# A change to a kernel

A Trainium2 kernel in Tile for eight cores. Each change is traced through the code before it is run; then its result is given, and at the end why.

## The reference

~~~python
import numpy as np
import jax
import jax.numpy as jnp
def _softmax(x, axis=-1):
    return jax.nn.softmax(x, axis=axis)
def _gelu(x):
    return jax.nn.gelu(x, approximate=True)
def _silu(x):
    return jax.nn.silu(x)
def _sigmoid(x):
    return jax.nn.sigmoid(x)
def _layernorm(x, axis=-1, eps=1e-05):
    m = jnp.mean(x, axis=axis, keepdims=True)
    v = jnp.var(x, axis=axis, keepdims=True)
    return (x - m) / jnp.sqrt(v + eps)
def _scatter_add(tgt, idx, src, axis=0):
    return tgt.at[idx].add(src)
def _segment_sum(src, seg, n):
    return jax.ops.segment_sum(src, seg, n)
kernel_name = 'mk_adj_resnorm_d2_adj_r2_9e34f1'
def setup_float32(seed: int=0):
    np.random.seed(seed)
    _w = jnp.asarray
    def _rec_inputs():
        import jax
        import jax.numpy as jnp
        _gk = jax.random.key(0)
        x = -0.0005207 + 1.001 * jax.random.normal(jax.random.fold_in(_gk, 1), (4096, 256), jnp.float32)
        _w = (1.0 + jnp.arange(4096, dtype=jnp.float32)) ** (-0.5)
        _w = _w / _w.mean()
        _pij = jnp.clip(0.00195312 * _w[:, None] * _w[None, :], 0.0, 1.0)
        _a = jax.random.uniform(jax.random.fold_in(_gk, 2), (4096, 4096)) < _pij
        _af = _a.astype(jnp.float32)
        adj = _af
        return (x, adj)
    x, adj = _rec_inputs()
    def _L0_gnn_setup():
        import jax, jax.numpy as jnp
        import numpy as np
        N = 2048
        INPUT_DIM = 256
        KEY_DIM = 64
        OUT_DIM = 256
        N_HEADS = 8
        IDENTITY_BIAS = 0.01
        MASK_VAL = 1e+16
        def _xavier(key, shape, gain=np.sqrt(2.0)):
            std = gain * np.sqrt(2.0 / (shape[-2] + shape[-1]))
            return jax.random.normal(key, shape, dtype=jnp.float32) * np.float32(std)
        key = jax.random.key(0)
        kx, ka, kk, kq, kv, ko = jax.random.split(key, 6)
        node_matrix = jax.random.normal(kx, (N, INPUT_DIM), dtype=jnp.float32)
        adjacency_matrix = jax.random.bernoulli(ka, 0.01, (N, N)).astype(jnp.float32)
        Wks = _xavier(kk, (N_HEADS, INPUT_DIM, KEY_DIM))
        Wqs = _xavier(kq, (N_HEADS, INPUT_DIM, KEY_DIM))
        Wvs = _xavier(kv, (N_HEADS, INPUT_DIM, KEY_DIM))
        Wo = _xavier(ko, (N_HEADS, KEY_DIM, OUT_DIM))
        return {'node_matrix': node_matrix, 'adjacency_matrix': adjacency_matrix, 'Wks': Wks, 'Wqs': Wqs, 'Wvs': Wvs, 'Wo': Wo}
    _L0_gnn_all = _L0_gnn_setup()
    _L0_gnn_in = {k: v for k, v in _L0_gnn_all.items() if k in ('Wks', 'Wqs', 'Wvs', 'Wo')}
    del _L0_gnn_all
    def _L1_gnn_setup():
        import jax, jax.numpy as jnp
        import numpy as np
        N = 8192
        F_IN = 256
        F_OUT = 256
        key = jax.random.key(0)
        k = jax.random.split(key, 6)
        h = jax.random.normal(k[0], (N, F_IN), dtype=jnp.float32)
        adj = jax.random.uniform(k[1], (N, N), dtype=jnp.float32)
        W_neigh = jax.random.normal(k[2], (F_OUT, F_IN), dtype=jnp.float32) * (1.0 / np.sqrt(F_IN))
        b_neigh = jax.random.normal(k[3], (F_OUT,), dtype=jnp.float32) * 0.01
        W_self = jax.random.normal(k[4], (F_OUT, F_IN), dtype=jnp.float32) * (1.0 / np.sqrt(F_IN))
        b_self = jax.random.normal(k[5], (F_OUT,), dtype=jnp.float32) * 0.01
        return {'h': h, 'adj': adj, 'W_neigh': W_neigh, 'b_neigh': b_neigh, 'W_self': W_self, 'b_self': b_self}
    _L1_gnn_all = _L1_gnn_setup()
    _L1_gnn_in = {k: v for k, v in _L1_gnn_all.items() if k in ('W_neigh', 'b_neigh', 'W_self', 'b_self')}
    del _L1_gnn_all
    return {'x': x, 'adj': adj, 'L0_gnn_Wks': _L0_gnn_in['Wks'], 'L0_gnn_Wqs': _L0_gnn_in['Wqs'], 'L0_gnn_Wvs': _L0_gnn_in['Wvs'], 'L0_gnn_Wo': _L0_gnn_in['Wo'], 'L1_gnn_W_neigh': _L1_gnn_in['W_neigh'], 'L1_gnn_b_neigh': _L1_gnn_in['b_neigh'], 'L1_gnn_W_self': _L1_gnn_in['W_self'], 'L1_gnn_b_self': _L1_gnn_in['b_self']}
def reference_float32(x, adj, L0_gnn_Wks, L0_gnn_Wqs, L0_gnn_Wvs, L0_gnn_Wo, L1_gnn_W_neigh, L1_gnn_b_neigh, L1_gnn_W_self, L1_gnn_b_self):
    import jax
    import jax.numpy as jnp
    def _L0_gnn_ref(node_matrix, adjacency_matrix, Wks, Wqs, Wvs, Wo):
        import jax, jax.numpy as jnp
        import numpy as np
        N = 2048
        INPUT_DIM = 256
        KEY_DIM = 64
        OUT_DIM = 256
        N_HEADS = 8
        IDENTITY_BIAS = 0.01
        MASK_VAL = 1e+16
        def _xavier(key, shape, gain=np.sqrt(2.0)):
            std = gain * np.sqrt(2.0 / (shape[-2] + shape[-1]))
            return jax.random.normal(key, shape, dtype=jnp.float32) * np.float32(std)
        n = node_matrix.shape[0]
        kd = Wks.shape[-1]
        eye = jnp.eye(n, dtype=node_matrix.dtype)
        adj = jnp.maximum(adjacency_matrix, eye)
        q = jnp.einsum('nd,hdk->hnk', node_matrix, Wqs)
        k = jnp.einsum('nd,hdk->hnk', node_matrix, Wks)
        v = jnp.einsum('nd,hdk->hnk', node_matrix, Wvs)
        scores = jnp.einsum('hqk,hmk->hqm', q, k) * kd ** (-0.5)
        scores = scores + IDENTITY_BIAS * eye - MASK_VAL * (1.0 - adj)
        att = jax.nn.softmax(scores, axis=-1)
        return jnp.einsum('hqm,hmk,hko->qo', att, v, Wo)
    def _L1_gnn_ref(h, adj, W_neigh, b_neigh, W_self, b_self):
        import jax, jax.numpy as jnp
        import numpy as np
        N = 8192
        F_IN = 256
        F_OUT = 256
        deg = jnp.sum(adj, axis=1, keepdims=True) + 1e-05
        adj_norm = adj / deg
        h_neigh = adj_norm @ h
        out = h_neigh @ W_neigh.T + b_neigh + h @ W_self.T + b_self
        return jax.nn.relu(out)
    x = _layernorm(x + _L0_gnn_ref(x, adj, L0_gnn_Wks, L0_gnn_Wqs, L0_gnn_Wvs, L0_gnn_Wo), axis=-1)
    x = _layernorm(x + _L1_gnn_ref(x, adj, L1_gnn_W_neigh, L1_gnn_b_neigh, L1_gnn_W_self, L1_gnn_b_self), axis=-1)
    return x
_drawn_inputs = setup_float32
def setup_float32(seed=0):
    import zlib
    import numpy as np
    out = dict(_drawn_inputs(seed))
    spreads = {}
    factors = {'L1_gnn_b_neigh': 8.0, 'L1_gnn_b_self': 8.0}
    for name, (base, spread) in spreads.items():
        noise = np.random.default_rng([zlib.crc32(name.encode()), seed]).standard_normal(out[name].shape)
        drawn = base * np.exp(spread * noise) if base else spread * noise
        out[name] = jnp.asarray(drawn.astype(out[name].dtype))
    for name, factor in factors.items():
        out[name] = (out[name] * factor).astype(out[name].dtype)
    return out
def setup_inputs():
    return {k: jnp.asarray(v).astype(jnp.bfloat16) for k, v in setup_float32(0).items()}
def reference(**inputs):
    out = reference_float32(**{k: v.astype(jnp.float32) for k, v in inputs.items()})
    return jax.tree.map(lambda v: v.astype(jnp.bfloat16), out)
~~~

## The kernel

This version passes the check below.

~~~python
import ml_dtypes
import numpy as np
import concourse.bass as bass
from concourse import mybir
A = mybir.AluOpType
F = mybir.ActivationFunctionType
X = mybir.AxisListType.X
BF = mybir.dt.bfloat16
F32 = mybir.dt.float32
F16 = mybir.dt.float16
U32 = mybir.dt.uint32
TA, TB = 4, 8
P = 128
NI = 4
NH = 8
NT = 32
BIG = 1.0e16
def input_shard_spec():
    return {}
def ap_of(t, offset, pattern):
    return bass.AP(t.tensor if hasattr(t, "tensor") else t, offset, pattern)
def kernel(tc, ins, outs):
    nc = tc.nc
    x, adj = ins["x"], ins["adj"]
    Wk, Wq, Wv, Wo = (ins["L0_gnn_" + n] for n in ("Wks", "Wqs", "Wvs", "Wo"))
    Wn, bn = ins["L1_gnn_W_neigh"], ins["L1_gnn_b_neigh"]
    Ws, bs = ins["L1_gnn_W_self"], ins["L1_gnn_b_self"]
    out = outs[0]
    pid = nc.sync.partition_id()
    bfn = ml_dtypes.bfloat16
    cb = np.zeros((P, 5 * P + 2), np.float32)
    cb[:, 0:P] = np.eye(P)
    kk, mm = np.meshgrid(np.arange(P), np.arange(P), indexing="ij")
    cb[:, P:2 * P] = np.where(kk < mm, 0.0, -1.0)
    cb[:, 2 * P:3 * P] = (np.arange(P) - P)[None, :]
    cb[:, 3 * P:4 * P] = np.eye(P)
    cb[:64, 4 * P] = 1.0
    cb[64:, 4 * P + 1] = 1.0
    cb[:, 4 * P + 2:] = 1.0
    cb_d = nc.inline_tensor(cb.astype(bfn), name="cb_c")
    cf = np.zeros((P, P), np.float32)
    cf[:, 0:32] = (np.arange(32) % TA != 0)[None, :]
    cf[:, 32:64] = (np.arange(32) % TB != 0)[None, :]
    cf[:, 64:P] = np.concatenate([np.eye(64), np.eye(64)], 0)
    cf_d = nc.inline_tensor(cf, name="cf_c")
    nid_d = nc.inline_tensor(np.tile(np.arange(8, dtype=np.float32)[:, None, None], (1, P, 1)), name="nid_c")
    xr = x[:, :].rearrange("(p i c) d -> c p i d", i=NI, c=8)
    adr = adj[:, :].rearrange("(p i c) m -> c p i m", i=NI, c=8)
    from contextlib import ExitStack
    with ExitStack() as es:
        cp = es.enter_context(tc.sbuf_pool(name="consts", bufs=1))
        wp = es.enter_context(tc.sbuf_pool(name="work", bufs=2))
        inner = es.enter_context(ExitStack())
        pp = es.enter_context(tc.psum_pool(name="ps", bufs=2))
        adjp = inner.enter_context(tc.sbuf_pool(name="adjp", bufs=1))
        ohp = inner.enter_context(tc.sbuf_pool(name="ohp", bufs=4))
        ep = inner.enter_context(tc.sbuf_pool(name="ep", bufs=4))
        b01 = cp.tile([P, 1], F32, name="b01")
        nc.vector.memset(b01[:], 0.01)
        mh5 = cp.tile([P, 1], F32, name="mh5")
        nc.vector.memset(mh5[:], -0.5)
        warm = cp.tile([P, 512], BF, name="warm")
        nc.vector.memset(warm[:], 0.0)
        tab = cp.tile([P, 1], F32, name="tab")
        nc.scalar.activation(tab[:], b01[:], F.Exp)
        aT = cp.tile([P, NI, 32, 129], F16, name="aT")
        ids = cp.tile([P, 32], F32, name="ids")
        nc.gpsimd.iota(ids[:], pattern=[[1, 32]], base=-2048, channel_multiplier=32, allow_small_or_imprecise_dtypes=True)
        for i in range(NI):
            nc.gpsimd.tensor_copy(aT[:, i, :, 64], ids[:])
        xg = cp.tile([P, NI, 12, 256], BF, name="xg")
        def heat(n):
            for k in range(n):
                pw = pp.tile([P, 512], F32, name="pw", tag="z%d" % (k % 3), bufs=1)
                nc.tensor.matmul(pw[:], lhsT=warm[:, 0:P], rhs=warm[:], start=True, stop=True)
        heat(12)
        ao = [adjp.tile([P, 4096], BF, name="ao", bufs=4) for i in range(NI)]
        xo = cp.tile([P, NI, 256], BF, name="xo")
        wq = cp.tile([P, 2, NH, 64], BF, name="wq")
        wk = cp.tile([P, 2, NH, 64], BF, name="wk")
        wv = cp.tile([P, 2, NH, 64], BF, name="wv")
        cbt = cp.tile([P, 5 * P + 2], BF, name="cbt")
        nc.scalar.dma_start(out=cbt[:], in_=cb_d[:, :])
        def load_w(t, w):
            for a in range(2):
                nc.sync.dma_start(out=t[:, a], in_=w[:, a * P:(a + 1) * P, :].rearrange("h p k -> p h k"))
        def load_a(i):
            nc.sync.dma_start(out=ao[i][:], in_=adr[bass.ds(pid, 1), :, i, :].rearrange("c p m -> (c p) m"))
        load_a(0)
        nc.sync.dma_start(out=xo[:], in_=xr[bass.ds(pid, 1)].rearrange("c p i d -> (c p) i d"))
        load_w(wq, Wq)
        load_w(wk, Wk)
        cft = cp.tile([P, P], F32, name="cft")
        nc.sync.dma_start(out=cft[:], in_=cf_d[:, :])
        dg16 = cp.tile([P, NI], BF, name="dg16")
        for i in range(NI):
            nc.sync.dma_start(out=dg16[:, i:i + 1], in_=bass.AP(adj, pid * 4097 + i * 8 * 4097, [[32 * 4097, P], [1, 1]]))
        load_a(1)
        load_w(wv, Wv)
        load_a(2)
        wo = cp.tile([P, 4, 256], BF, name="wo")
        nc.sync.dma_start(out=wo[:], in_=Wo[:, :, :].rearrange("(b t) k o -> (t k) b o", t=2))
        wn = cp.tile([P, 2, 256], BF, name="wn")
        ws = cp.tile([P, 2, 256], BF, name="ws")
        nc.sync.dma_start(out=wn[:], in_=Wn[:, :].rearrange("(a p) d -> p a d", p=P))
        nc.sync.dma_start(out=ws[:], in_=Ws[:, :].rearrange("(a p) d -> p a d", p=P))
        brow = cp.tile([P, 2, 256], BF, name="brow")
        nc.sync.dma_start(out=brow[0:1, 0, :], in_=bn[None, :])
        nc.sync.dma_start(out=brow[0:1, 1, :], in_=bs[None, :])
        load_a(3)
        ident, rankm, iom = cbt[:, 0:P], cbt[:, P:2 * P], cbt[:, 2 * P:3 * P]
        idsel, ones = cbt[:, 3 * P:4 * P + 2], cbt[:, 4 * P + 2:]
        def copy(k, dst, src):
            (nc.scalar.copy if k else nc.vector.tensor_copy)(dst, src)
        ring = [0]
        def bank(shape, dt, wide=True):
            tags = ("m", "z0", "sc", "m", "z1", "pk", "m", "z2") if wide else ("m",)
            ring[0] += 1
            tag = tags[ring[0] % len(tags)]
            return pp.tile(shape, dt, name="bk", tag=tag, bufs=3 if tag == "m" else 1)
        def transposes(dst, srcs, k=0, wide=True):
            for j, (d, ss) in enumerate(zip(dst, srcs)):
                pt = bank([P, len(ss), P], BF, wide)
                for e, s1 in enumerate(ss):
                    nc.tensor.transpose(pt[:, e, :], s1, ident)
                copy((j + k) % 2, d, pt[:])
        wkT = cp.tile([P, 4, 256], BF, name="wkT")
        xoT = cp.tile([P, 2, NI, P], BF, name="xoT")
        qT = cp.tile([P, 4, 512], BF, name="qT")
        qps = {}
        def head_blocks(w):
            return [[w[:, a, 2 * b:2 * b + 2, :].rearrange("p h k -> p (h k)") for a in range(2)] for b in range(4)]
        def prep_q():
            transposes([wkT[:, b].rearrange("p (a d) -> p a d", a=2) for b in range(4)], head_blocks(wk))
            transposes([xoT[:, a] for a in range(2)], [[xo[:, i, a * P:(a + 1) * P] for i in range(NI)] for a in range(2)])
            for b in range(4):
                pm = bank([P, 512], F32)
                for a in range(2):
                    nc.tensor.matmul(pm[:], lhsT=wq[:, a, 2 * b:2 * b + 2, :].rearrange("p h k -> p (h k)"),
                                     rhs=xoT[:, a].rearrange("p i q -> p (i q)"), start=(a == 0), stop=(a == 1))
                (nc.scalar.mul if b % 2 else nc.vector.tensor_scalar_mul)(qT[:, b, :], pm[:], 0.125)
        def prep_qp(i, wide=False):
            qps[i] = ep.tile([P, 2, 2, NH, 64], BF, name="qp", bufs=2)
            for a in range(2):
                pm = [bank([P, 4, P], F32, wide) for f in range(2)]
                for b in range(4):
                    for f in range(2):
                        r = slice(64 * f, 64 * f + 64)
                        nc.tensor.matmul(pm[f][:, b, :], lhsT=wkT[r, b, a * P:(a + 1) * P], rhs=qT[r, b, i * P:(i + 1) * P], start=True, stop=True)
                for f in range(2):
                    copy(f if wide else 0, qps[i][:, a, :, f::2, :].rearrange("p g h q -> p h g q"), pm[f][:].rearrange("p h (g q) -> p h g q", g=2))
                yield
        maskT = cp.tile([P, NI, 12, 64], BF, name="maskT")
        idx = cp.tile([P, NI, 12], U32, name="idx")
        over = cp.tile([P, NI], F32, name="over")
        selfm = cp.tile([P, NI, 64], BF, name="selfm")
        slots = cp.tile([P, NI, 64], BF, name="slots")
        io8 = cp.tile([P, P, 8], BF, name="io8")
        nc.vector.tensor_copy(io8[:], iom.unsqueeze(2).to_broadcast([P, P, 8]))
        def lists_t(i, wide=False):
            v = ao[i][:].rearrange("p (m t) -> p t m", t=32)
            pres = wp.tile([P, 2, 32], BF, name="pres")
            for j, t0 in enumerate(range(0, 32, 3)):
                n = min(3, 32 - t0)
                pt = bank([P, 3, 130], F32, wide)
                for e in range(n):
                    nc.tensor.matmul(pt[:, e], lhsT=v[:, t0 + e, :], rhs=idsel, start=True, stop=True)
                nc.vector.tensor_scalar_min(pres[:, :, t0:t0 + n].rearrange("p g t -> p t g"), pt[:, 0:n, P:P + 2], 1.0)
                o = bass.AP(aT[:].tensor, aT[:, i, t0, 0].offset, [list(aT[:].ap[0]), [129, n], [65, 2], [1, 64]])
                copy(j % (2 if wide else 4) != 1, o, pt[:, 0:n, 0:P].rearrange("p t (g q) -> p t g q", g=2))
                yield
            incl = wp.tile([P, 64], BF, name="incl")
            pf = pres[:].rearrange("p g t -> p (g t)")
            nc.vector.tensor_tensor_scan(incl[:], cft[:, 0:64], pf, 0.0, op0=A.mult, op1=A.add)
            ps = pp.tile([P, 512], F32, name="ps", tag="m", bufs=3)
            nc.tensor.matmul(ps[:, 0:64], lhsT=rankm, rhs=pf, start=True, stop=False)
            nc.tensor.matmul(ps[:, 0:64], lhsT=ones, rhs=incl[:], start=False, stop=True)
            nc.vector.scalar_tensor_tensor(slots[:, i, :], pf, -128.0, ps[:, 0:64], op0=A.mult, op1=A.add)
            ov = wp.tile([P, 64], F32, name="ov")
            nc.vector.tensor_tensor_reduce(ov[:], ps[:, 0:64], pf, 1.0, 0.0, op0=A.mult, op1=A.max, accum_out=over[:, i:i + 1])
            sw = wp.tile([P, 1], F32, name="sw")
            nc.vector.tensor_scalar(sw[:], dg16[:, i:i + 1], -float(np.exp(-0.01)), 1.0, op0=A.mult, op1=A.add)
            nc.vector.tensor_scalar(selfm[:, i, :], cft[:, 64:128], sw[:], None, op0=A.mult)
            yield
        def lists_u(i):
          for us in ([0, 1], [2, 3], [4, 5], [6, 7], [8, 9], [10, 11]) if i == 0 else ([0, 1, 2, 3], [4, 5, 6, 7], [8, 9, 10, 11]):
            pk = pp.tile([P, 4, 65], F32, name="pk", tag="pk", bufs=1)
            inA = us[0] < 8
            for e, u in enumerate(us):
                ts = [u * TA + k for k in range(TA)] if inA else [(u - 8) * TB + k for k in range(TB)]
                if not inA or e % 2 == 0:
                    oh = ohp.tile([P, P, 8], BF, name="oh")
                    col = ts[0] if inA else 32 + ts[0]
                    nc.vector.tensor_tensor(oh[:], io8[:], slots[:, i, col:col + 8].unsqueeze(1).to_broadcast([P, P, 8]), op=A.is_equal)
                for k, t in enumerate(ts):
                    nc.tensor.matmul(pk[:, e, :], lhsT=oh[:, :, t % 8], rhs=aT[:, i, t, 0:65] if inA else aT[:, i, t, 64:129],
                                     start=(k == 0), stop=(k == len(ts) - 1))
                    yield
            (m0, i0), n = (0, 64) if inA else (1, 0), len(us)
            nc.vector.tensor_scalar_add(idx[:, i, us[0]:us[0] + n], pk[:, 0:n, i0], 2048.0)
            nc.scalar.copy(maskT[:, i, us[0]:us[0] + n, :], pk[:, 0:n, m0:m0 + 64])
            for u in us:
                nc.gpsimd.indirect_dma_start(out=xg[:, i, u, :256], out_offset=None, in_=x[:, :],
                                             in_offset=bass.IndirectOffsetOnAxis(ap=idx[:, i, u:u + 1], axis=0))
        zTs = {}
        lsum = cp.tile([P, NI, 2, 4], F32, name="lsum")
        def bc(m):
            return m.unsqueeze(1).to_broadcast([P, NH, 64])
        pselfs, zs, xts, lastexp = {}, {}, {}, [None]
        def qrhs(a, i, g):
            return qps[i][:, a, g].rearrange("p h q -> p (h q)")
        def attn_self(i):
            sc = pp.tile([P, 512], F32, name="sc", tag="sc", bufs=1)
            for a in range(2):
                for g in range(2):
                    r = slice(64 * g, 64 * g + 64)
                    nc.tensor.matmul(sc[r, :], lhsT=xoT[:, a, i, r], rhs=qrhs(a, i, g), start=(a == 0), stop=(a == 1))
            e0 = ep.tile([P, NH, 64], BF, name="e0")
            nc.scalar.activation(e0[:].rearrange("p h q -> p (h q)"), sc[:], F.Exp, bias=b01[:])
            pselfs[i] = ep.tile([P, NH, 64], BF, name="pself", bufs=2)
            nc.vector.tensor_tensor(pselfs[i][:], e0[:], bc(selfm[:, i, :]), op=A.mult)
        def fetch(i, u):
            pt = pp.tile([P, 2, P], BF, name="ptx", tag="m", bufs=3)
            for a in range(2):
                nc.tensor.transpose(pt[:, a, :], xg[:, i, u, a * P:(a + 1) * P], ident)
            xts[i, u] = ep.tile([P, 2, P], BF, name="xt")
            nc.scalar.copy(xts[i, u][:], pt[:])
        def zacc(z, lhs, rhs, start, stop, r=slice(0, P)):
            for b in range(4):
                w = lhs[:, 2 * b:2 * b + 2, :].rearrange("p h q -> p (h q)")
                nc.tensor.matmul(z[b // 2][:, b % 2, :], lhsT=w, rhs=rhs, start=start and b % 2 == 0, stop=stop and b % 2 == 1)
                nc.tensor.matmul(z[2][:, b:b + 1], lhsT=w, rhs=ones[r, 0:1], start=start and b == 0, stop=stop and b == 3)
        def attn_u(i, u):
            g = 0 if u < 8 else 1
            xt = xts.pop((i, u))
            sc = pp.tile([P, 512], F32, name="sc", tag="sc", bufs=1)
            for a in range(2):
                nc.tensor.matmul(sc[:], lhsT=xt[:, a, :], rhs=qrhs(a, i, g), start=(a == 0), stop=(a == 1))
            e0 = ep.tile([P, NH, 64], BF, name="e0")
            lastexp[0] = nc.scalar.activation(e0[:].rearrange("p h q -> p (h q)"), sc[:], F.Exp)
            e1 = ep.tile([P, NH, 64], BF, name="e1")
            nc.vector.tensor_tensor(e1[:], e0[:], bc(maskT[:, i, u, :]), op=A.mult)
            return e1
        def attn_z(i, u, e1):
            g = 0 if u < 8 else 1
            if u in (0, 8):
                zs[i, g] = [pp.tile([P, 2, 256] if b < 2 else [P, 4], F32, name="z%d" % b, tag="z%d" % b, bufs=1) for b in range(3)]
                r = slice(64 * g, 64 * g + 64)
                zacc(zs[i, g], pselfs[i][r], xo[r, i, :], True, False, r)
            zacc(zs[i, g], e1, xg[:, i, u, :256], False, u in (7, 11))
            if u in (7, 11):
                finish_z(i, g)
        def finish_z(i, g):
            z = zs.pop((i, g))
            rl = wp.tile([P, 4], F32, name="rl")
            zn = ep.tile([P, 4, 256], BF, name="zn", bufs=2)
            nc.vector.tensor_copy(lsum[:, i, g, :], z[2][:])
            nc.vector.reciprocal(rl[:], lsum[:, i, g, :])
            for b in range(4):
                (nc.vector.tensor_scalar_mul if b % 2 else nc.scalar.mul)(zn[:, b, :], z[b // 2][:, b % 2, :], rl[:, b:b + 1])
            r = slice(64 * g, 64 * g + 64)
            if g == 0:
                zTs[i] = ep.tile([P, 2, NH, P], BF, name="zT", bufs=2)
            for a in range(2):
                pt = pp.tile([P, 4, P], BF, name="pt", tag="m", bufs=3)
                for b in range(4):
                    nc.tensor.transpose(pt[:, b, :], zn[:, b, a * P:(a + 1) * P], ident)
                copy(a, zTs[i][:, a, :, r], pt[:].rearrange("p b (h q) -> p (b h) q", h=2))
        wnT = cp.tile([P, 2, 256], BF, name="wnT")
        wsT = cp.tile([P, 2, 256], BF, name="wsT")
        def prep_n():
            for t, w in ((wnT, wn), (wsT, ws)):
                transposes([t[:, a].rearrange("p (o d) -> p o d", o=2) for a in range(2)],
                           [[w[:, o, a * P:(a + 1) * P] for o in range(2)] for a in range(2)], wide=False)
        rdeg = cp.tile([P, NI], F32, name="rdeg")
        junk = ep.tile([P, 1024], BF, name="junk", bufs=1)
        dsum = cp.tile([P, NI, 4], F32, name="dsum")
        def degree(i, k, behind):
            with tc.issue_after(behind.ins):
                nc.scalar.activation(junk[:], ao[i][:, 1024 * k:1024 * k + 1024], F.Copy, accum_out=dsum[:, i, k:k + 1])
            if k == 3:
                nc.vector.tensor_reduce(rdeg[:, i:i + 1], dsum[:, i, :], axis=X, op=A.add)
                nc.vector.tensor_scalar_add(rdeg[:, i:i + 1], rdeg[:, i:i + 1], 1e-5)
                nc.vector.reciprocal(rdeg[:, i:i + 1], rdeg[:, i:i + 1])
        def layernorm(dst, src, dst2=None):
            st = wp.tile([P, 6], F32, name="st")
            nc.vector.bn_stats(st[:], src)
            mv = wp.tile([P, 2], F32, name="mv")
            nc.vector.bn_aggr(mv[:], st[:])
            ve = wp.tile([P, 1], F32, name="ve")
            nc.vector.tensor_scalar_add(ve[:], mv[:, 1:2], 1e-5)
            rs = wp.tile([P, 1], F32, name="rs")
            nc.gpsimd.tensor_tensor(rs[:], ve[:], mh5[:], op=A.pow)
            nc.vector.tensor_scalar(dst, src, mv[:, 0:1], rs[:], op0=A.subtract, op1=A.mult)
            if dst2 is not None:
                nc.vector.tensor_scalar(dst2, src, mv[:, 0:1], rs[:], op0=A.subtract, op1=A.mult)
        mine = cp.tile([P, NI, 256], BF, name="mine")
        x1f = cp.tile([P, NI, 256], F32, name="x1f")
        every = cp.tile([P, NI, 8, 256], BF, name="every")
        wslf = cp.tile([P, NI, 256], F32, name="wslf")
        x1T = cp.tile([P, 2, NI, P], BF, name="x1T")
        def epilogue(i, pool):
            zT = zTs.pop(i)
            po = pp.tile([P, 4, P], F32, name="po", tag="m", bufs=3)
            for b in range(4):
                for a in range(2):
                    for h in range(2):
                        nc.tensor.matmul(po[64 * h:64 * h + 64, b, :], lhsT=wv[:, a, 2 * b + h, :], rhs=zT[:, a, 2 * b + h, :], start=(a == 0), stop=(a == 1))
            oT = pool.tile([P, 4, P], BF, name="oT", bufs=2)
            nc.scalar.copy(oT[:], po[:])
            pm = pp.tile([P, 512], F32, name="pm", tag="m", bufs=3)
            for b in range(4):
                nc.tensor.matmul(pm[:, :256], lhsT=oT[:, b, :], rhs=wo[:, b, :], start=(b == 0), stop=(b == 3))
            r1 = wp.tile([P, 256], F32, name="r1")
            nc.vector.tensor_tensor(r1[:], pm[:, :256], xo[:, i, :], op=A.add)
            layernorm(mine[:, i, :], r1[:], x1f[:, i, :])
        def self_part(i):
            transposes([x1T[:, :, i, :]], [[mine[:, i, a * P:(a + 1) * P] for a in range(2)]], wide=False)
            pn = pp.tile([P, 512], F32, name="pn", tag="m", bufs=3)
            for a in range(2):
                nc.tensor.matmul(pn[:, :256], lhsT=x1T[:, a, i, :], rhs=wsT[:, a, :], start=(a == 0), stop=False)
            for k in range(2):
                nc.tensor.matmul(pn[:, :256], lhsT=ones[0:1, :], rhs=brow[0:1, k, :], start=False, stop=(k == 1))
            nc.scalar.copy(wslf[:, i, :], pn[:, :256])
        def dense(fb):
            xa = every[:].rearrange("p i c d -> p (i c) d")
            nc.sync.dma_start(out=xa, in_=x[:, :].rearrange("(t p) d -> p t d", p=P))
            xT = fb.tile([P, 2, 4096], BF, name="xT")
            for t in range(0, NT, 2):
                transposes([xT[:, a, t * P:(t + 2) * P].rearrange("p (t q) -> p t q", t=2) for a in range(2)],
                           [[xa[:, t + e, a * P:(a + 1) * P] for e in range(2)] for a in range(2)], wide=False)
            row = fb.tile([P, 1], F32, name="row")
            iot = fb.tile([P, 512], F32, name="iot")
            nc.gpsimd.iota(iot[:], pattern=[[1, 512]], base=0, channel_multiplier=-32, allow_small_or_imprecise_dtypes=True)
            nc.sync.dma_start(out=row[:], in_=nid_d[bass.ds(pid, 1)].rearrange("c p o -> (c p) o"))
            for i in range(NI):
                bias = fb.tile([P, 4096], BF, name="bias")
                nc.sync.dma_start(out=bias[:], in_=adr[bass.ds(pid, 1), :, i, :].rearrange("c p m -> (c p) m"))
                for n in range(8):
                    b = bias[:, n * 512:(n + 1) * 512]
                    eye = fb.tile([P, 512], F32, name="eye")
                    nc.vector.tensor_scalar(eye[:], iot[:], float(n * 512 - 8 * i), row[:], op0=A.add, op1=A.is_equal)
                    nc.vector.tensor_tensor(b, b, eye[:], op=A.max)
                    nc.vector.tensor_scalar(b, b, 1.0, BIG, op0=A.subtract, op1=A.mult)
                    nc.vector.scalar_tensor_tensor(b, eye[:], 0.01, b, op0=A.mult, op1=A.add)
                zTs[i] = fb.tile([P, 2, NH, P], BF, name="zTd")
                for h in range(NH):
                    r = slice(64 * (h % 2), 64 * (h % 2) + 64)
                    qh = fb.tile([P, 2, P], BF, name="qh")
                    for a in range(2):
                        pm = bank([P, 512], F32, wide=False)
                        nc.tensor.matmul(pm[:, 0:P], lhsT=wkT[r, h // 2, a * P:(a + 1) * P], rhs=qT[r, h // 2, i * P:(i + 1) * P], start=True, stop=True)
                        nc.vector.tensor_copy(qh[:, a, :], pm[:, 0:P])
                    sc = fb.tile([P, 4096], F32, name="scd")
                    for n in range(8):
                        pm = bank([P, 512], F32, wide=False)
                        for a in range(2):
                            nc.tensor.matmul(pm[:], lhsT=qh[:, a, :], rhs=xT[:, a, n * 512:(n + 1) * 512], start=(a == 0), stop=(a == 1))
                        nc.vector.tensor_tensor(sc[:, n * 512:(n + 1) * 512], pm[:], bias[:, n * 512:(n + 1) * 512], op=A.add)
                    nm = fb.tile([P, 1], F32, name="nm")
                    nc.vector.tensor_reduce(nm[:], sc[:], axis=X, op=A.max, negate=True)
                    pr = fb.tile([P, 4096], BF, name="pr")
                    l = fb.tile([P, 1], F32, name="l")
                    nc.scalar.activation(pr[:], sc[:], F.Exp, bias=nm[:], accum_out=l[:])
                    rl = fb.tile([P, 1], F32, name="rld")
                    nc.vector.reciprocal(rl[:], l[:])
                    nc.vector.tensor_scalar_mul(pr[:], pr[:], rl[:])
                    pz = [pp.tile([P, 512], F32, name="pzd", tag="z%d" % a, bufs=1) for a in range(2)]
                    for t in range(0, NT, 4):
                        prT = fb.tile([P, 4, P], BF, name="prT")
                        transposes([prT[:]], [[pr[:, (t + e) * P:(t + e + 1) * P] for e in range(4)]], wide=False)
                        for e in range(4):
                            for a in range(2):
                                nc.tensor.matmul(pz[a][:, :P], lhsT=xa[:, t + e, a * P:(a + 1) * P], rhs=prT[:, e, :], start=(t + e == 0), stop=(t + e == NT - 1))
                    for a in range(2):
                        copy(a, zTs[i][:, a, h, :], pz[a][:, :P])
                epilogue(i, fb)
                self_part(i)
            with tc.collective(replica_groups=[list(range(8))], shared_outs=[every[:]], sems=NI) as cc:
                for i in range(NI):
                    cc.remote_dma_broadcast_einops(every[:, i], mine[:, i, :], remote_sem=cc.sems[i], repeat="R p f -> S p R f")
                    cc.wait_inc(cc.sems[i], 16, acquire=[every[:, i]])
        def pull(gen, n):
            for _ in range(n):
                if next(gen, "end") == "end":
                    return
        pull(lists_t(0, wide=True), 99)
        g0 = lists_u(0)
        pull(g0, 8)
        prep_q()
        pull(prep_qp(0, wide=True), 99)
        pull(g0, 99)
        steps = [(i, u) for i in range(NI) for u in range(12)]
        for (i, u) in steps[:3]:
            fetch(i, u)
        ok = cp.tile([P, 2], BF, name="ok")
        oks = cp.tile([P, 8, 2], BF, name="oks")
        flag = cp.tile([P, 1], U32, name="flag")
        LO, HI = 1.0e-25, 1.0e20
        def verdict(cc):
            lf = lsum[:].rearrange("p i g b -> p (i g b)")
            v = wp.tile([P, 36], F32, name="v", bufs=1)
            nc.vector.tensor_scalar(v[:, 0:32], lf, LO, None, op0=A.is_ge)
            nc.vector.scalar_tensor_tensor(v[:, 0:32], lf, HI, v[:, 0:32], op0=A.is_le, op1=A.mult)
            nc.vector.tensor_scalar(v[:, 32:36], over[:], 127.5, None, op0=A.is_le)
            nc.vector.tensor_reduce(ok[:, 0:1], v[:], axis=X, op=A.min)
            nc.vector.tensor_copy(ok[:, 1:2], ok[:, 0:1])
            cc.remote_dma_broadcast_einops(oks[:], ok[:], remote_sem=cc.sems[NI], repeat="R p f -> S p R f")
            cc.wait_inc(cc.sems[NI], 16, acquire=[oks[:]])
        with tc.collective(replica_groups=[list(range(8))], shared_outs=[every[:], oks[:]], sems=NI + 1) as cc:
            def send(i):
                cc.remote_dma_broadcast_einops(every[:, i], mine[:, i, :], remote_sem=cc.sems[i], repeat="R p f -> S p R f")
                cc.wait_inc(cc.sems[i], 16, acquire=[every[:, i]])
            e1s = {}
            for k, (i, u) in enumerate(steps):
                if u == 0:
                    more = i + 1 < NI
                    gt, gu, gq = (lists_t(i + 1), lists_u(i + 1), prep_qp(i + 1)) if more else [iter(())] * 3
                    attn_self(i)
                if k + 3 < len(steps):
                    fetch(*steps[k + 3])
                e1s[k] = attn_u(i, u)
                if k > 1:
                    attn_z(*steps[k - 2], e1s.pop(k - 2))
                if u < 3:
                    pull(gt, 4)
                else:
                    pull(gu, 8)
                if 6 <= u < 8:
                    pull(gq, 1)
                if u == 11:
                    pull(gu, 99)
                if i == 0 and u == 10:
                    prep_n()
                if u == 4 and i > 0:
                    epilogue(i - 1, ep)
                    send(i - 1)
                if u == 9 and i > 0:
                    self_part(i - 1)
            attn_z(*steps[-2], e1s.pop(len(steps) - 2))
            attn_z(*steps[-1], e1s.pop(len(steps) - 1))
            epilogue(NI - 1, ep)
            send(NI - 1)
            verdict(cc)
            for i in range(NI):
                for k in range(4):
                    degree(i, k, lastexp[0])
        self_part(NI - 1)
        inner.close()
        lp = es.enter_context(tc.sbuf_pool(name="late", bufs=1))
        def all_verdicts():
            pv = pp.tile([P, 512], F32, name="pv", tag="m", bufs=3)
            nc.tensor.matmul(pv[:, 0:16], lhsT=ones, rhs=oks[:].rearrange("p r f -> p (r f)"), start=True, stop=True)
            mn = wp.tile([P, 1], F32, name="mn", bufs=1)
            nc.vector.tensor_reduce(mn[:], pv[:, 0:16], axis=X, op=A.min)
            nc.vector.tensor_scalar(flag[:], mn[:], 127.5, None, op0=A.is_lt)
        hT = cp.tile([P, 2, 512], BF, name="hT")
        mine2 = cp.tile([P, NI, 256], BF, name="mine2")
        every2 = lp.tile([P, NI, 8, 256], BF, name="every2")
        outr = out[:, :].rearrange("(p i c) d -> i p c d", i=NI, c=8)
        def gather_tiles(pz, i2, f):
            for c in range(8):
                t = c + 8 * i2
                o = bass.AP(aT[:].tensor, aT[:, 2 * f, t, 0].offset, [list(aT[:].ap[0]), [32 * 129, 2], [65, 2], [1, 64]])
                for a in range(2):
                    nc.tensor.matmul(pz[f][a][:, 0:256].rearrange("p (i g q) -> p i g q", i=2, g=2), lhsT=every[:, i2, c, a * P:(a + 1) * P],
                                     rhs=o, start=(i2 == 0 and c == 0), stop=(i2 == 3 and c == 7))
        def second_layer():
            pz = [[pp.tile([P, 512], F32, name="pz", tag=("z0", "z1", "z2", "pk")[2 * f + a], bufs=1) for a in range(2)] for f in range(2)]
            for i2 in range(3):
                for f in range(2):
                    gather_tiles(pz, i2, f)
            with tc.collective(replica_groups=[list(range(8))], shared_outs=[every2[:]], sems=NI) as cc:
                for i in range(NI):
                    if i % 2 == 0:
                        gather_tiles(pz, 3, i // 2)
                        for a in range(2):
                            copy(a, hT[:, a, i * P:(i + 2) * P], pz[i // 2][a][:, 0:256])
                    pn = pp.tile([P, 512], F32, name="pn", tag="sc", bufs=1)
                    for a in range(2):
                        nc.tensor.matmul(pn[:, :256], lhsT=hT[:, a, i * P:(i + 1) * P], rhs=wnT[:, a, :], start=(a == 0), stop=(a == 1))
                    hn = wp.tile([P, 256], F32, name="hn")
                    nc.vector.scalar_tensor_tensor(hn[:], pn[:, :256], rdeg[:, i:i + 1], wslf[:, i, :], op0=A.mult, op1=A.add)
                    r2 = wp.tile([P, 256], F32, name="r2")
                    nc.vector.scalar_tensor_tensor(r2[:], hn[:], 0.0, x1f[:, i, :], op0=A.max, op1=A.add)
                    layernorm(mine2[:, i, :], r2[:])
                    cc.remote_dma_broadcast_einops(every2[:, i], mine2[:, i, :], remote_sem=cc.sems[i], repeat="R p f -> S p R f")
                    cc.wait_inc(cc.sems[i], 16, acquire=[every2[:, i]])
                    if i == 0:
                        first_post()
            for i in range(NI):
                nc.sync.dma_start(out=outr[i], in_=every2[:, i])
        first_post = all_verdicts
        second_layer()
        first_post = lambda: None
        unsafe = nc.values_load(flag[0:1, 0:1], min_val=0, max_val=1)
        with tc.If(unsafe != 0):
            with tc.sbuf_pool(name="dense", bufs=1) as fb:
                dense(fb)
            second_layer()
~~~

## The check

Each version is built for the chip and then run in the instruction-level simulator with its race detector on. The run must end, and the outputs must be finite and agree with the reference within bounds. A version can fail by a data race, a semaphore race, a deadlock, NaN or inf, wrong values, a read of memory that it has not written, or a refusal by the build. The simulator fills memory that was never written with NaN and refuses most reads of bytes that still belong to an earlier tile. Tile gives a tile its slot at its first write; tiles of one tag take their slots in the order in which the code first writes them, while other ready work may be reordered; a deadlock over slots is found when the kernel is built.

## Change 1, to the kernel above

~~~diff
--- before.py
+++ after.py
@@ -15,6 +15,9 @@
 NH = 8
 NT = 32
 BIG = 1.0e16
+OFF = -1.0e4
+CAP = 50.0
+LO, HI = 1.0e-25, 1.0e20
 def input_shard_spec():
     return {}
 def ap_of(t, offset, pattern):
@@ -38,10 +41,11 @@
     cb[64:, 4 * P + 1] = 1.0
     cb[:, 4 * P + 2:] = 1.0
     cb_d = nc.inline_tensor(cb.astype(bfn), name="cb_c")
-    cf = np.zeros((P, P), np.float32)
+    cf = np.zeros((P, 3 * 64), np.float32)
     cf[:, 0:32] = (np.arange(32) % TA != 0)[None, :]
     cf[:, 32:64] = (np.arange(32) % TB != 0)[None, :]
     cf[:, 64:P] = np.concatenate([np.eye(64), np.eye(64)], 0)
+    cf[:, P:] = (cf[:, 64:P] - 1) * -OFF
     cf_d = nc.inline_tensor(cf, name="cf_c")
     nid_d = nc.inline_tensor(np.tile(np.arange(8, dtype=np.float32)[:, None, None], (1, P, 1)), name="nid_c")
     xr = x[:, :].rearrange("(p i c) d -> c p i d", i=NI, c=8)
@@ -55,12 +59,15 @@
         adjp = inner.enter_context(tc.sbuf_pool(name="adjp", bufs=1))
         ohp = inner.enter_context(tc.sbuf_pool(name="ohp", bufs=4))
         ep = inner.enter_context(tc.sbuf_pool(name="ep", bufs=4))
+        boff = cp.tile([P, 1], F32, name="boff")
+        nc.vector.memset(boff[:], OFF)
         b01 = cp.tile([P, 1], F32, name="b01")
         nc.vector.memset(b01[:], 0.01)
         mh5 = cp.tile([P, 1], F32, name="mh5")
         nc.vector.memset(mh5[:], -0.5)
-        warm = cp.tile([P, 512], BF, name="warm")
-        nc.vector.memset(warm[:], 0.0)
+        maskT = cp.tile([P, NI, 12, 64], BF, name="maskT")
+        warm = maskT[:, 0].rearrange("p u q -> p (u q)")[:, 0:512]
+        nc.vector.memset(warm, 0.0)
         tab = cp.tile([P, 1], F32, name="tab")
         nc.scalar.activation(tab[:], b01[:], F.Exp)
         aT = cp.tile([P, NI, 32, 129], F16, name="aT")
@@ -72,7 +79,7 @@
         def heat(n):
             for k in range(n):
                 pw = pp.tile([P, 512], F32, name="pw", tag="z%d" % (k % 3), bufs=1)
-                nc.tensor.matmul(pw[:], lhsT=warm[:, 0:P], rhs=warm[:], start=True, stop=True)
+                nc.tensor.matmul(pw[:], lhsT=warm[:, 0:P], rhs=warm, start=True, stop=True)
         heat(12)
         ao = [adjp.tile([P, 4096], BF, name="ao", bufs=4) for i in range(NI)]
         xo = cp.tile([P, NI, 256], BF, name="xo")
@@ -90,7 +97,7 @@
         nc.sync.dma_start(out=xo[:], in_=xr[bass.ds(pid, 1)].rearrange("c p i d -> (c p) i d"))
         load_w(wq, Wq)
         load_w(wk, Wk)
-        cft = cp.tile([P, P], F32, name="cft")
+        cft = cp.tile([P, 3 * 64], F32, name="cft")
         nc.sync.dma_start(out=cft[:], in_=cf_d[:, :])
         dg16 = cp.tile([P, NI], BF, name="dg16")
         for i in range(NI):
@@ -150,10 +157,9 @@
                 for f in range(2):
                     copy(f if wide else 0, qps[i][:, a, :, f::2, :].rearrange("p g h q -> p h g q"), pm[f][:].rearrange("p h (g q) -> p h g q", g=2))
                 yield
-        maskT = cp.tile([P, NI, 12, 64], BF, name="maskT")
         idx = cp.tile([P, NI, 12], U32, name="idx")
         over = cp.tile([P, NI], F32, name="over")
-        selfm = cp.tile([P, NI, 64], BF, name="selfm")
+        selfm = cp.tile([P, NI, 64], F32, name="selfm")
         slots = cp.tile([P, NI, 64], BF, name="slots")
         io8 = cp.tile([P, P, 8], BF, name="io8")
         nc.vector.tensor_copy(io8[:], iom.unsqueeze(2).to_broadcast([P, P, 8]))
@@ -179,8 +185,8 @@
             ov = wp.tile([P, 64], F32, name="ov")
             nc.vector.tensor_tensor_reduce(ov[:], ps[:, 0:64], pf, 1.0, 0.0, op0=A.mult, op1=A.max, accum_out=over[:, i:i + 1])
             sw = wp.tile([P, 1], F32, name="sw")
-            nc.vector.tensor_scalar(sw[:], dg16[:, i:i + 1], -float(np.exp(-0.01)), 1.0, op0=A.mult, op1=A.add)
-            nc.vector.tensor_scalar(selfm[:, i, :], cft[:, 64:128], sw[:], None, op0=A.mult)
+            nc.vector.tensor_scalar_mul(sw[:], dg16[:, i:i + 1], float(np.log1p(-np.exp(-0.01))))
+            nc.vector.scalar_tensor_tensor(selfm[:, i, :], cft[:, 64:P], sw[:], cft[:, P:], op0=A.mult, op1=A.add)
             yield
         def lists_u(i):
           for us in ([0, 1], [2, 3], [4, 5], [6, 7], [8, 9], [10, 11]) if i == 0 else ([0, 1, 2, 3], [4, 5, 6, 7], [8, 9, 10, 11]):
@@ -198,7 +204,7 @@
                     yield
             (m0, i0), n = (0, 64) if inA else (1, 0), len(us)
             nc.vector.tensor_scalar_add(idx[:, i, us[0]:us[0] + n], pk[:, 0:n, i0], 2048.0)
-            nc.scalar.copy(maskT[:, i, us[0]:us[0] + n, :], pk[:, 0:n, m0:m0 + 64])
+            nc.scalar.activation(maskT[:, i, us[0]:us[0] + n, :], pk[:, 0:n, m0:m0 + 64], F.Identity, bias=boff[:], scale=-OFF)
             for u in us:
                 nc.gpsimd.indirect_dma_start(out=xg[:, i, u, :256], out_offset=None, in_=x[:, :],
                                              in_offset=bass.IndirectOffsetOnAxis(ap=idx[:, i, u:u + 1], axis=0))
@@ -209,16 +215,18 @@
         pselfs, zs, xts, lastexp = {}, {}, {}, [None]
         def qrhs(a, i, g):
             return qps[i][:, a, g].rearrange("p h q -> p (h q)")
+        def capped_exp(e1, sc, m, **kw):
+            e0 = ep.tile([P, NH, 64], F32, name="e0", bufs=3)
+            nc.vector.scalar_tensor_tensor(e0[:], sc[:].rearrange("p (h q) -> p h q", h=NH), CAP, bc(m), op0=A.min, op1=A.add)
+            return nc.scalar.activation(e1[:], e0[:], F.Exp, **kw)
         def attn_self(i):
             sc = pp.tile([P, 512], F32, name="sc", tag="sc", bufs=1)
             for a in range(2):
                 for g in range(2):
                     r = slice(64 * g, 64 * g + 64)
                     nc.tensor.matmul(sc[r, :], lhsT=xoT[:, a, i, r], rhs=qrhs(a, i, g), start=(a == 0), stop=(a == 1))
-            e0 = ep.tile([P, NH, 64], BF, name="e0")
-            nc.scalar.activation(e0[:].rearrange("p h q -> p (h q)"), sc[:], F.Exp, bias=b01[:])
             pselfs[i] = ep.tile([P, NH, 64], BF, name="pself", bufs=2)
-            nc.vector.tensor_tensor(pselfs[i][:], e0[:], bc(selfm[:, i, :]), op=A.mult)
+            capped_exp(pselfs[i], sc, selfm[:, i, :], bias=b01[:])
         def fetch(i, u):
             pt = pp.tile([P, 2, P], BF, name="ptx", tag="m", bufs=3)
             for a in range(2):
@@ -236,10 +244,8 @@
             sc = pp.tile([P, 512], F32, name="sc", tag="sc", bufs=1)
             for a in range(2):
                 nc.tensor.matmul(sc[:], lhsT=xt[:, a, :], rhs=qrhs(a, i, g), start=(a == 0), stop=(a == 1))
-            e0 = ep.tile([P, NH, 64], BF, name="e0")
-            lastexp[0] = nc.scalar.activation(e0[:].rearrange("p h q -> p (h q)"), sc[:], F.Exp)
             e1 = ep.tile([P, NH, 64], BF, name="e1")
-            nc.vector.tensor_tensor(e1[:], e0[:], bc(maskT[:, i, u, :]), op=A.mult)
+            lastexp[0] = capped_exp(e1, sc, maskT[:, i, u, :])
             return e1
         def attn_z(i, u, e1):
             g = 0 if u < 8 else 1
@@ -254,7 +260,7 @@
             z = zs.pop((i, g))
             rl = wp.tile([P, 4], F32, name="rl")
             zn = ep.tile([P, 4, 256], BF, name="zn", bufs=2)
-            nc.vector.tensor_copy(lsum[:, i, g, :], z[2][:])
+            nc.vector.tensor_scalar_max(lsum[:, i, g, :], z[2][:], 1.0e-30)
             nc.vector.reciprocal(rl[:], lsum[:, i, g, :])
             for b in range(4):
                 (nc.vector.tensor_scalar_mul if b % 2 else nc.scalar.mul)(zn[:, b, :], z[b // 2][:, b % 2, :], rl[:, b:b + 1])
@@ -273,11 +279,10 @@
                 transposes([t[:, a].rearrange("p (o d) -> p o d", o=2) for a in range(2)],
                            [[w[:, o, a * P:(a + 1) * P] for o in range(2)] for a in range(2)], wide=False)
         rdeg = cp.tile([P, NI], F32, name="rdeg")
-        junk = ep.tile([P, 1024], BF, name="junk", bufs=1)
         dsum = cp.tile([P, NI, 4], F32, name="dsum")
         def degree(i, k, behind):
             with tc.issue_after(behind.ins):
-                nc.scalar.activation(junk[:], ao[i][:, 1024 * k:1024 * k + 1024], F.Copy, accum_out=dsum[:, i, k:k + 1])
+                nc.scalar.activation(ao[i][:, 1024 * k:1024 * k + 1024], ao[i][:, 1024 * k:1024 * k + 1024], F.Copy, accum_out=dsum[:, i, k:k + 1])
             if k == 3:
                 nc.vector.tensor_reduce(rdeg[:, i:i + 1], dsum[:, i, :], axis=X, op=A.add)
                 nc.vector.tensor_scalar_add(rdeg[:, i:i + 1], rdeg[:, i:i + 1], 1e-5)
@@ -396,7 +401,6 @@
         ok = cp.tile([P, 2], BF, name="ok")
         oks = cp.tile([P, 8, 2], BF, name="oks")
         flag = cp.tile([P, 1], U32, name="flag")
-        LO, HI = 1.0e-25, 1.0e20
         def verdict(cc):
             lf = lsum[:].rearrange("p i g b -> p (i g b)")
             v = wp.tile([P, 36], F32, name="v", bufs=1)
~~~

### Trace

1. Hunks in order.
 - Module constants `OFF`, `CAP`, `LO`, `HI`.
 - `cf` and `cft` grow from 128 to 192 fp32 columns.
 - `boff` [P,1] is filled with -1e4.
 - `warm` becomes a view of `maskT[:, 0]`, and `maskT` is created earlier.
 - `selfm` becomes F32 and holds an additive term, from `sw` and the new `cft[:, P:]`.
 - `maskT` is written by an Identity ACTIVATE with scale and bias.
 - `capped_exp`: VectorE reads bank `sc` and writes F32 `e0` (tag `e0`, `bufs=3`); ScalarE writes `e1` or `pself`.
 - `lsum` is clamped at 1e-30.
 - `junk` is gone; `degree` writes `ao` in place.
 - The local `LO, HI` is gone.

2. Constants. `cf[:, P:]` is 192-128 = 64 wide, and `cf[:, 64:P]` is 64 wide, so the assignment fits. The identity gives (1-1)*1e4 = 0 on the diagonal and (0-1)*1e4 = -1e4 elsewhere. The DMA copies [128,192] to [128,192]. Scan mask `cft[:, 0:64]` keeps its columns. `verdict` finds `LO`, `HI` at module level with equal values.

3. Space per partition. Consts: `warm` -1024 B, `selfm` 512 to 1024 B (+512), `cft` 512 to 768 B (+256), `boff` 4 B before padding. Net is about -220 to -250 B. In `ep`: `e0` was 4 x 1024 = 4096 B and is 3 x 2048 = 6144 B, so +2048; `junk` was 1024 x 2 = 2048 B and is removed. Net 0. The peak with `adjp`, `ohp`, `ep` and the later one with `late` and `dense` both shrink slightly.

4. `warm` inside `maskT`. Does `heat` read unwritten bytes? Image 0 is 12*64 = 768 columns; the view takes 0:512 and `nc.vector.memset(warm, 0.0)` covers them all; the lhsT slice 0:128 lies within. The later writer is `lists_u(0)`, first trip us=[0,1], columns 0:128. It must follow the twelve heat matmuls. These are accesses of one tile, so the access history records a WAR edge. Columns 512:768 are written by u=8..11 before `attn_u(0, 8)` reads them. There is one tile under its own tag with `bufs=1`, so the earlier creation disturbs no slot order.

5. Mask values. A filled slot gives `pk` = 1 for an edge and fma(1, 1e4, -1e4) = 0 exactly. No edge or an empty slot gives -1e4, stored in bf16 as about -9984. Could `pk` be something between? Each slot's one-hot picks at most one row of 0/1 adjacency, since the slots are ranks; overflow is still caught by `over`. The index column is not part of 0:64 with m0=0, nor of 1:65 with m0=1 in the second form (index at column 0). ScalarE reads PSUM and writes bf16 SBUF, with a pointer bias on 128 partitions; the Trainium skill's ScalarE page allows immediates or `[128,1]` pointers for scale and bias. `boff` is memset before any of this and the RAW edge is tracked.

6. Self term. `sw` = dg * log(1-exp(-0.01)) = dg * (-4.61). With dg=0 the diagonal of `selfm` is 0, and Exp with `b01` gives exp(s+0.01), the identity-biased entry. With dg=1 the list already contributes exp(s), and the extra is exp(s+0.01)*(1-exp(-0.01)) = exp(s+0.01)-exp(s). The sum is right in both cases. Off the diagonal, -1e4 makes exp zero. The old multiplicative factors were 1 and 1-exp(-0.01), so the algebra agrees. `scalar_tensor_tensor` takes two SBUF inputs starting at partition 0 and an fp32 pointer scalar: one quadrant.

7. `capped_exp` operands. `sc[:]` [P,512] is viewed as [P,8,64]; `qrhs` is also h-major then q, so head and query line up with `bc(m)`. One input is in PSUM and one in SBUF, which meets the limit of one PSUM tensor. `sc` is fully written: `attn_self` fills rows 0:64 and 64:128, and `attn_u` fills all rows. The cap comes before the mask: min(s,50)+0, or at most 50-9984, whose exp is 0. Does the cap alter real scores? Weight std is about 0.112, so q and k variance is about 3.2, and score std about 3.2*8/8 = 3.2; 50 is fifteen sigma. exp(50) is 5e21, finite in bf16 and above `HI`, so an active cap would go to the dense path.

8. Slots. Could three `e0` slots deadlock? Writes go `attn_self(0)`, `attn_u(0,0)`, `attn_u(0,1)`, then `attn_u(0,2)` needs the first, which is released by the Exp into `pself`. That Exp needs a `pself` slot (2) that is free at i=0,1. At i=2 it waits for `pself(0)`, whose last reader is `attn_z(0,8)`, issued long before. A middle trip: at k=20, `e1` (4 slots) reuses k=16's, whose reader `attn_z` was written at k=18. At the last, k=47 reuses 43, read at 45. Every wait points backward in program order. `sc`, with one bank, is now freed by VectorE, before the Exp, so no cycle arises there either.

9. Cross-engine order. The e0-to-e1 hop is now VectorE then ScalarE, both inside tracked tiles, so the semaphores are generated. The readers of `e1` and `pself` on TensorE follow a ScalarE writer instead of a VectorE one; tracked equally. `lastexp[0]` gets the returned activation, so `behind.ins` is still a ScalarE instruction.

10. `degree` in place. Who reads `ao[i]` afterwards? `lists_t(i)` matmuls read it strided and are traced earlier, so the write waits on them. Chunks k=0..3 are disjoint: 0:1024 up to 3072:4096. The ACTIVATE has equal input and output addresses and dtype, at a unit step, one element stream; copying bf16 through fp32 returns the same bytes anyway. `dense` reloads from `adr`. `inner.close()` releases `ao` after these accessors.

11. `lsum` clamp. Healthy sums exceed 1e-30 and are unchanged; a zero becomes 1e-30, whose reciprocal 1e30 is finite, and `LO`=1e-25 still flags it. `tensor_scalar_max` is not used elsewhere in the print, though `tensor_scalar_min`, `_mul` and `_add` are; its definition is not printed.

12. Weighing. No fault was found. The riskiest new access is the heat operand living in `maskT[:, 0]`, closed by the tracked WAR between the heat matmuls and the `lists_u(0)` activation; next is the in-place `ao` write, closed by its last reader being `lists_t`. Numerics lose one bf16 rounding. The remaining doubt is the unprinted builder helper. The forecast is a pass.

Verdict before the run: it passes the check (chance of passing: 88 in 100).

### Result

The version passed the check.

## Why change 1 passed

A near version produced NaN or inf:

~~~text
concourse.bass_interp.WorkerFailure: Worker process crashed during simulation: 1 (exit code 1), 2 (exit code 1), 3 (exit code 1), 4 (exit code 1), 5 (exit code 1), 6 (exit code 1), 7 (exit code 1), 8 (exit code 1)
Worker 1 raised bass_rust.NonfiniteError: dt.float32@sc_513_set:[[512, 128], [1, 512]]_acted has 20806 nonfinite elements, 31.7474365234375%
(The other workers' errors are in this exception's `raised`, and on stderr.)
~~~

From that version to this one (the hunks that bear on the fault; 10 others are left out):

~~~diff
--- before.py
+++ after.py
@@ -16,4 +16,7 @@
 NT = 32
 BIG = 1.0e16
+OFF = -1.0e4
+CAP = 50.0
+LO, HI = 1.0e-25, 1.0e20
 def input_shard_spec():
     return {}
@@ -210,4 +216,8 @@
         def qrhs(a, i, g):
             return qps[i][:, a, g].rearrange("p h q -> p (h q)")
+        def capped_exp(e1, sc, m, **kw):
+            e0 = ep.tile([P, NH, 64], F32, name="e0", bufs=3)
+            nc.vector.scalar_tensor_tensor(e0[:], sc[:].rearrange("p (h q) -> p h q", h=NH), CAP, bc(m), op0=A.min, op1=A.add)
+            return nc.scalar.activation(e1[:], e0[:], F.Exp, **kw)
         def attn_self(i):
             sc = pp.tile([P, 512], F32, name="sc", tag="sc", bufs=1)
@@ -216,8 +226,6 @@
                     r = slice(64 * g, 64 * g + 64)
                     nc.tensor.matmul(sc[r, :], lhsT=xoT[:, a, i, r], rhs=qrhs(a, i, g), start=(a == 0), stop=(a == 1))
-            e0 = ep.tile([P, NH, 64], BF, name="e0")
-            nc.scalar.activation(e0[:].rearrange("p h q -> p (h q)"), sc[:], F.Exp, bias=b01[:], scale=60.0)
             pselfs[i] = ep.tile([P, NH, 64], BF, name="pself", bufs=2)
-            nc.vector.tensor_tensor(pselfs[i][:], e0[:], bc(selfm[:, i, :]), op=A.mult)
+            capped_exp(pselfs[i], sc, selfm[:, i, :], bias=b01[:])
         def fetch(i, u):
             pt = pp.tile([P, 2, P], BF, name="ptx", tag="m", bufs=3)
@@ -237,8 +245,6 @@
             for a in range(2):
                 nc.tensor.matmul(sc[:], lhsT=xt[:, a, :], rhs=qrhs(a, i, g), start=(a == 0), stop=(a == 1))
-            e0 = ep.tile([P, NH, 64], BF, name="e0")
-            lastexp[0] = nc.scalar.activation(e0[:].rearrange("p h q -> p (h q)"), sc[:], F.Exp, scale=60.0)
             e1 = ep.tile([P, NH, 64], BF, name="e1")
-            nc.vector.tensor_tensor(e1[:], e0[:], bc(maskT[:, i, u, :]), op=A.mult)
+            lastexp[0] = capped_exp(e1, sc, maskT[:, i, u, :])
             return e1
         def attn_z(i, u, e1):
~~~

The change could most easily have broken at the Exp. `capped_exp` first writes `min(sc, CAP) + m` on VectorE and only then runs `F.Exp`. With `CAP = 50.0` and masks at most 0, the largest argument is 50.01 (with `b01`). exp(50.01) is about 5.2e21, finite in fp32 and bf16. Masked entries sit near -1e4 and give 0. An unmasked score at the cap would push its sum past `HI`, so `verdict` would choose the dense path.

The near version ran `F.Exp` straight on `sc` with `scale=60.0` and no bound. fp32 exp overflows above about 88.7, so any score above about 1.48 became inf, before the mask multiply or `verdict` could act. The message names `sc_513 ... _acted`: 20806 of 128*512 = 65536 elements, 31.75 %. A normal spread of about 3.1 gives that share, close to the trace's 3.2. Which of `attn_self` or `attn_u` made it is not named.

The deciding rule comes from the message: a nonfinite value in an activation's result fails. This version both removes the scale and adds the cap. The earlier passing kernel had neither and was protected by scores of moderate size at scale 1. No run of the cap with `scale=60.0` is shown.

On a chip. No chip run of this version is shown, and a pass in the simulator leaves that open.

The trace in hindsight. Step 7 decided it: the cap precedes the mask and the Exp, and "exp(50) is 5e21, finite in bf16" holds on recount, as does the score spread of 3.2. Step 12 ranked the heat operand in `maskT[:, 0]` as the riskiest access, though the near version broke at the Exp. Step 11 rested on a guess that `tensor_scalar_max` exists, since its definition is not printed; the pass settles that the build accepts it. The pass also shows that the build and the simulator found no fault in the `warm` view, the in-place `degree` write or the three `e0` slots; a deadlock over those slots would have been found at the build.

To carry over. When a softmax takes no row maximum, check the largest argument that reaches each Exp before any mask multiply or later fallback: masking and a verdict after the Exp cannot undo an inf that the simulator traps there.
